# A change to a kernel

A Trainium2 kernel in raw Bass. Each change is traced through the code before it is run; then its result is given, and at the end why.

## The inputs

From the reference program:

~~~python
kernel_name = 'mk_gps_d2_gnn_r8_24d7ae'
~~~

The reference program's inputs, by name, type and shape:

~~~text
x: float32 [1250, 768]
src: int32 [40000]
dst: int32 [40000]
edge_weight: float32 [40000]
L0_gnn_W1: float32 [768, 768]
L0_gnn_a_src1: float32 [8, 96]
L0_gnn_a_dst1: float32 [8, 96]
L0_gnn_b1: float32 [768]
L0_gnn_W2: float32 [768, 768]
L0_gnn_a_src2: float32 [1, 768]
L0_gnn_a_dst2: float32 [1, 768]
L0_gnn_b2: float32 [768]
L0_mix_W_qkv: float32 [2304, 768]
L0_mix_W_proj: float32 [768, 768]
L0_mix_b_proj: float32 [768]
L0_ffn_Wg: float32 [768, 8]
L0_ffn_W1: float32 [8, 768, 384]
L0_ffn_b1: float32 [8, 384]
L0_ffn_W2: float32 [8, 384, 768]
L0_ffn_b2: float32 [8, 768]
L1_gnn_Wd: float32 [768, 24]
L1_gnn_bd: float32 [24]
L1_gnn_Wu: float32 [24, 768]
L1_gnn_bu: float32 [768]
L1_gnn_W1: float32 [768, 256]
L1_gnn_b1: float32 [256]
L1_gnn_W2: float32 [256, 768]
L1_gnn_b2: float32 [768]
L1_mix_w_qkv: float32 [768, 2304]
L1_mix_w_proj: float32 [768, 768]
L1_mix_ln_in_g: float32 [768]
L1_mix_ln_in_b: float32 [768]
L1_mix_ln_out_g: float32 [768]
L1_mix_ln_out_b: float32 [768]
L1_ffn_w1: float32 [256, 768, 16]
L1_ffn_w2: float32 [768, 256, 16]
~~~

## The kernel

This version passes the check below. Parts that the changes do not touch are left out, as marked.

~~~python
from contextlib import ExitStack
import concourse.bass as bass
from concourse import mybir
ALU = mybir.AluOpType
ACT = mybir.ActivationFunctionType
AXX = mybir.AxisListType.X
F32 = mybir.dt.float32
I32 = mybir.dt.int32
BF16 = mybir.dt.bfloat16
FP16 = mybir.dt.float16
STAGE = 99
NODES, D, EDGES = 1250, 768, 40000
P = 128
TILE = 125
NT = NODES // TILE
KT = D // P
HALF = D // 2
HEADS, HC = 8, D // 8
FH, FD = 12, 64
EXP, DF = 8, 384
# ... lines 21 to 25 left out
SPLINE_H = 8.0 / 13.0
FAR = -1.0e30
COLS = [(0, 312), (624, 313)]
ET = -(-EDGES // P)
WIN = 32
NB = 40
NODES_P = WIN * NB
TB = EDGES * WIN // NODES // P
PRE = 4
SPREAD = 16
CHUNKS = -(-ET // SPREAD)
ECOLS = PRE + 3 * P
KINDS = 4
RING = 8
# ... lines 40 to 45 stand in the diff
        packets[key] = len(packets)
    def piece(*key):
        pieces[key] = len(pieces)
        return key
    def used(*keys):
        for k in keys:
            last[k] = len(packets) - 1
    def transposes(s):
        for i in range(NT):
            packet("T", s, i)
# ... lines 56 to 89 left out
            packet("agg", h - 1)
    transposes("x2")
    token_major("h2", ("gW2", 0), ("gW2", 1))
    packet("srow2", 0)
    packet("srow2", 1)
    for w in range(2):
        packet("drow2", w, 0)
# ... lines 97 to 118 stand in the diff
        packet("ad", n)
    for k in range(KT):
        for n in range(2):
            packet("ah", k, n)
    w = piece("cW1")
    for i in range(NT):
        packet("cg", i)
# ... lines 126 to 153 left out
def build(nc: bass.Bass, A, out):
    packets, pieces, last = make_plan()
    with ExitStack() as ctx:
        def sem(name):
            return ctx.enter_context(nc.semaphore(name))
        R_ACC, R_XT, R_CT, R_AA, R_H, R_WS = 7680, 7500, 7680, 12800, 7760, 7680
        arena = ctx.enter_context(nc.sbuf_tensor("arena", [P, R_ACC + R_XT + R_CT + R_AA + R_H + R_WS], F32))
        small = ctx.enter_context(nc.sbuf_tensor("small", [P, 2080], F32))
        ps = ctx.enter_context(nc.psum_tensor("ps", [P, 4, 1024], F32))
# ... lines 163 to 165 left out
        xt_r = region(R_ACC, R_XT)
        ct_r = region(R_ACC + R_XT, R_CT)
        aa_r = region(R_ACC + R_XT + R_CT, R_AA)
        h_r = region(R_ACC + R_XT + R_CT + R_AA, R_H)
        ws_r = region(R_ACC + R_XT + R_CT + R_AA + R_H, R_WS)
        acc = acc_r.rearrange("p (t d) -> p t d", t=NT)[0:TILE]
        xT = xt_r[:, 0:KT * NODES].rearrange("p (k n) -> p k n", k=KT)
        H = h_r[0:TILE, 0:NT * D].rearrange("p (t d) -> p t d", t=NT)
# ... lines 174 to 178 left out
        ident = cut(128)
# ... lines 180 to 183 left out
        stdv = cut(NT)[0:TILE]
# ... lines 185 to 192 left out
        rz = cut(NT)[0:TILE]
# ... lines 194 to 198 left out
        eb1 = cut(EXP * 3).rearrange("p (e f) -> p e f", e=EXP)
# ... lines 200 to 204 left out
        onesc = cut(1)
        eo = [0]
# ... lines 207 to 220 left out
        zero16 = ecut(256).bitcast(BF16)
# ... lines 222 to 225 left out
        WA = aa_r[0:TILE, :].rearrange("p (t n) -> p t n", t=NT)
# ... lines 227 to 234 left out
        H769 = h_r[0:TILE, 0:NT * (D + 1)].rearrange("p (t c) -> p t c", t=NT)
        negA = aa_r[0:TILE, 0:6250].bitcast(BF16).rearrange("p (t n) -> p t n", t=NT)
        negX = xt_r[0:TILE, 0:6250].bitcast(BF16).rearrange("p (t n) -> p t n", t=NT)
        dummy = aa_r[0:TILE, 6300:6300 + 625].bitcast(BF16)
        arow = aa_r[0:TILE, 7000:7000 + 2 * D].rearrange("p (w d) -> p w d", w=2)
        prod = aa_r[0:TILE, 8560:8560 + 2 * D].rearrange("p (w d) -> p w d", w=2)
        srow = aa_r[0:TILE, 10200:10200 + 2500].rearrange("p (b n) -> p b n", b=2)
# ... lines 242 to 256 stand in the diff
        wd = ws_r[:, 4700:4700 + KT * RANK].rearrange("p (k r) -> p k r", k=KT)
        G1 = xt_r[0:TILE, 0:NT * HID].rearrange("p (t c) -> p t c", t=NT)
        G2 = xt_r[0:TILE, 2560:2560 + NT * HID].rearrange("p (t c) -> p t c", t=NT)
        agT = ct_r[:, 2560:2560 + 2 * NODES].rearrange("p (k n) -> p k n", k=2)
        gtmp = ct_r[0:TILE, 0:NT * HID].rearrange("p (t c) -> p t c", t=NT)
        hin = aa_r[0:TILE, 0:NT * D].rearrange("p (t d) -> p t d", t=NT)
        vK = aa_r[0:TILE, 0:NT * D].rearrange("p (t d) -> p t d", t=NT)
# ... lines 264 to 274 left out
        wslot = [ws_r[:, 2304 * n:2304 * n + 2304] for n in range(3)]
# ... lines 276 to 286 left out
        packet_ready = sem("packet_ready")
# ... lines 288 to 293 left out
        def ev(name):
            if name not in events:
                events[name] = sem("ev_" + name)
            return events[name]
        def slot(g):
            return ps[:, g % 4, :]
# ... lines 300 to 305 left out
        def banks(g, w):
            return slot(g).rearrange("p (b n) -> p b n", b=2)[:, :, 0:w]
        class Tally:
            def __init__(self, engine, semaphore):
                self.engine, self.semaphore, self.n = engine, semaphore, 0
            def step(self, ins):
                ins.then_inc(self.semaphore, 1)
                self.n += 1
                return ins
            def settle(self):
                self.engine.wait_ge(self.semaphore, self.n)
        def take(engine, *key):
            g = packets[key]
            engine.wait_ge(packet_ready, g + 1)
            return g
        def give(ins, g):
            ins.then_inc(slot_free[g % 4], 1)
        def gone(engine, *key):
            g = packets[key]
            for q in range(max(0, g - 3), g + 1):
                engine.wait_ge(slot_free[q % 4], q // 4 + 1)
        def emptied(engine, *key):
            g = packets[key]
            engine.wait_ge(slot_free[g % 4], g // 4 + 1)
        block = ctx.enter_context(nc.Block())
        @block.sync
        def _(sp):
            def load(dst, src, name):
                sp.dma_start(dst, src, allow_slow_non_contiguous=(name == "cols")).then_inc(ev(name), 16)
            sp.wait_ge(ev("raw_filled"), 1)
            for a, t in enumerate((A["src"], A["dst"], A["edge_weight"])):
                t = t.bitcast(F32) if a < 2 else t
                full = t[0:2 * P * P].rearrange("(r p e) -> p r e", r=2, p=P)
# ... lines 339 to 348 left out
            def square(t, lo):
                return t[:, lo:lo + HALF].rearrange("(k p) n -> p k n", p=P)
# ... lines 351 to 353 left out
                  "vWp": (A["L1_mix_w_proj"], 0)}
            order = sorted(pieces, key=pieces.get)
            def send(key):
                n = pieces[key]
                if n >= 3:
                    sp.wait_ge(packet_ready, last[order[n - 3]] + 1)
                name = key[0]
# ... lines 361 to 371 stand in the diff
                elif name == "cW2":
# ... lines 373 to 379 stand in the diff
            sp.wait_ge(ev("rowb_used"), 1)
            load(rowb[0:TILE], A["L0_gnn_b2"].partition_broadcast(TILE), "rowb")
            sp.wait_ge(ev("mo_done"), 1)
            load(arow[:, 0, :], A["L0_gnn_a_src1"].rearrange("h c -> (h c)").partition_broadcast(TILE), "arow")
            load(arow[:, 1, :], A["L0_gnn_a_dst1"].rearrange("h c -> (h c)").partition_broadcast(TILE), "arow")
            for key in order[8:10]:
                send(key)
            sp.wait_ge(ev("rowb_used"), 2)
            load(rowb[0:TILE], A["L0_gnn_b1"].partition_broadcast(TILE), "rowb")
            sp.wait_ge(ev("neg_done"), 1)
            sp.dma_start(A["spill_n"], negA).then_inc(ev("spill"), 16)
            sp.wait_ge(packet_ready, packets["T", "x2", NT - 1] + 1)
            for key in order[10:12]:
                send(key)
            load(arow[:, 0, :], A["L0_gnn_a_src2"].rearrange("h c -> (h c)").partition_broadcast(TILE), "arow")
            load(arow[:, 1, :], A["L0_gnn_a_dst2"].rearrange("h c -> (h c)").partition_broadcast(TILE), "arow")
# ... lines 396 to 412 stand in the diff
            for key in (("cW1",), ("cW2",)):
                send(key)
            sp.wait_ge(ev("rowb_used"), 4)
            load(rowb[0:TILE], A["L1_gnn_b2"].partition_broadcast(TILE), "rowb")
            for key in order:
                if key[0] in ("vWk", "vWv", "vWq", "vWp"):
# ... lines 419 to 422 left out
            for key in order:
                if key[0] == "kW1":
                    n = pieces[key]
                    if n >= 3:
                        if order[n - 3][0] == "kW1":
                            c, b = order[n - 3][1:]
                            sp.wait_ge(ev("s1_mm"), c * NCP + b * 8 + 8)
                        else:
                            sp.wait_ge(packet_ready, last[order[n - 3]] + 1)
# ... lines 432 to 436 left out
                    if key == ("kW1", 0, 0):
                        sp.wait_ge(packet_ready, packets["T", "x4", NT - 1] + 1)
# ... lines 439 to 441 left out
            sp.wait_ge(ev("s1_mm"), (KT - 1) * NCP)
            for q in (2, 3, 4):
                lone(q)
            sp.wait_ge(ev("basis"), KT * NCP)
# ... lines 446 to 449 left out
            sp.wait_ge(packet_ready, packets["s1", 1, 1] + 1)
# ... lines 451 to 453 left out
            for i in range(NT):
                sp.wait_ge(ev("final"), i + 1)
                sp.dma_start(outv[:, i, :], acc[:, i, :]).then_inc(ev("out"), 16)
            sp.wait_ge(ev("out"), 16 * NT)
        @block.gpsimd
        def _(pool):
# ... lines 460 to 464 left out
            pool.memset(onesc, 1.0).then_inc(ev("raw_filled"), 1)
            own.step(pool.affine_select(out=ident, in_=ident, compare_op=ALU.not_equal, fill=1.0, base=0,
                                        pattern=[[-1, P]], channel_multiplier=1))
            own.settle()
            own.step(pool.tensor_copy(ident16, ident))
            own.step(pool.iota(iota_src, [[1, NODES]], base=0, channel_multiplier=0,
                               allow_small_or_imprecise_dtypes=True))
            own.step(pool.iota(iota_b, [[1, WIN]], base=0, channel_multiplier=0,
                               allow_small_or_imprecise_dtypes=True))
            own.step(pool.iota(hi_row[:, 0:376], [[WIN, 47], [0, 8]], base=WIN, channel_multiplier=0,
                               allow_small_or_imprecise_dtypes=True))
            own.step(pool.iota(centre, [[-2, NCP]], base=15, channel_multiplier=0,
                               allow_small_or_imprecise_dtypes=True))
# ... lines 478 to 481 left out
            pool.tensor_scalar(centre, centre, 0.5, 0.0, ALU.mult, ALU.add).then_inc(ev("consts"), 1)
# ... lines 483 to 489 left out
            def unstage(b, par, done):
# ... lines 491 to 494 left out
                pool.tensor_tensor(k[:, :, 3, :], k[:, :, 3, :], k[:, :, 2, :], ALU.add).then_inc(ev("unst_b"), 1)
                pool.wait_ge(ev("unst_b"), done + 1)
                pool.wait_ge(ev("unst_a"), done + 1)
                pool.tensor_tensor(WA[:, :, c], k[:, :, 3, :], k[:, :, 1, :], ALU.add).then_inc(ev("unstaged"), 1)
            with pool.Fori(0, NB // 2) as bp:
                for par in range(2):
                    unstage(bp * 2 + par, par, bp * 2 + par)
            pool.wait_ge(ev("unstaged"), NB + 2)
            for i in range(NT):
                own.step(pool.tensor_tensor(WA[:, i, i * TILE:i * TILE + TILE], WA[:, i, i * TILE:i * TILE + TILE],
# ... lines 505 to 510 stand in the diff
                g = packets[key]
                if g >= 4:
                    pe.wait_ge(slot_free[g % 4], g // 4)
                return g
            def ready(ins):
                ins.then_inc(packet_ready, 1)
            def weights(*key):
                n = pieces[key]
                pe.wait_ge(piece_in[n % 3], arrived(n))
                return wslot[n % 3]
            pe.wait_ge(ev("consts"), 1)
# ... lines 522 to 527 left out
            pe.matmul(ps[0:1, 3, 0:1], flagf[:, 0:1], onesc, start=True, stop=True).then_inc(ev("flag_sum"), 1)
# ... lines 529 to 540 left out
            def open_block(par, b):
                pe.wait_ge(ev("staged"), b + 1)
                for q in range(3):
                    pe.matmul(ps[0:TILE, 2 * par + q // 2, 512 * (q % 2):512 * (q % 2) + (512 if q < 2 else 256)],
                              zero16[:, 0:TILE], zero16[:, 0:512 if q < 2 else 256], start=True, stop=False,
                              skip_group_check=True)
# ... lines 547 to 564 left out
            def transposes(s, src, event):
                for i in range(NT):
                    pe.wait_ge(ev(event), i + 1)
                    g = take_slot("T", s, i)
                    for k in range(KT):
                        o = slot(g)[:, 512 * (k // 3) + TILE * (k % 3):512 * (k // 3) + TILE * (k % 3) + TILE]
                        mm = pe.transpose(o, src[:, i, k * P:k * P + P], ident[0:TILE, 0:TILE])
                    ready(mm)
# ... lines 573 to 583 left out
            def columns(g, n, rows, terms):
                lo, w = COLS[n]
                for b in range(2):
                    for t, (stat, mov) in enumerate(terms):
                        mm = pe.matmul(slot(g)[0:rows, 512 * b:512 * b + w], stat,
                                       mov[:, lo + b * w:lo + b * w + w],
                                       start=(t == 0), stop=(t == len(terms) - 1))
                return mm
# ... lines 592 to 668 left out
            broadcast_row([("drow2", 0, 0), ("drow2", 0, 1)], lambda i: gD1[:, i, 0:1])
            broadcast_row([("drow2", 1, 0), ("drow2", 1, 1)], lambda i: gD2[:, i, 0:1])
            pe.wait_ge(ev("A_in"), HEADS * NT + NT)
            for j in range(NT):
                g = take_slot("agg2", j)
                for b, (lo, w) in enumerate(((0, 385), (385, 384))):
                    for i in range(NT):
# ... lines 676 to 689 stand in the diff
                g = take_slot("cwT", n)
                for i in range(5):
                    mm = pe.transpose(slot(g)[0:EXP, 512 * (i // 4) + TILE * (i % 4):512 * (i // 4) + TILE * (i % 4) + TILE],
                                      cw[:, 5 * n + i, :], ident[0:TILE, 0:TILE])
                ready(mm)
            gone(pe, "cwT", 1)
            for i in range(NT):
                g = take_slot("eb", i)
                for b in range(2):
# ... lines 699 to 719 stand in the diff
            pe.wait_ge(ev("wa_back"), 16)
            g = take_slot("deg")
            for j in range(NT):
                for i in range(NT):
                    mm = pe.matmul(slot(g)[0:TILE, j:j + 1], WA[:, i, j * TILE:j * TILE + TILE], onesc[0:TILE],
                                   start=(i == 0), stop=(i == NT - 1))
            ready(mm)
            pe.wait_ge(ev("wd"), 32)
            for n in range(2):
                g = take_slot("ad", n)
                ready(columns(g, n, RANK, [(wd[:, k, :], xT[:, k, :]) for k in range(KT)]))
# ... lines 731 to 784 left out
            for f in range(KT * NCP):
# ... lines 786 to 789 left out
                for o in range(2):
                    for n in range(2):
                        g = packets["s1", o, n]
                        lo, wd_ = COLS[n]
# ... lines 794 to 815 left out
        def _(act):
            own = Tally(act, act_step)
            def leave(g, dst, src, func=ACT.Copy, **kw):
                give(act.activation(dst, src, func, **kw), g)
            act.wait_ge(ev("flag"), 1)
            flag = act.value_load(flagi[0:1, 0:1], min_val=0, max_val=EDGES)
            def stage_block(par, b, tiles):
                act.wait_ge(ev("unstaged"), b + 1)
                act.wait_ge(ev("tiles_done"), (b + 1) * tiles + CREDIT)
                src = ps[0:TILE, 2 * par:2 * par + 2, :].rearrange("p s n -> p (s n)")[:, 0:NT * P]
# ... lines 826 to 836 left out
            def root():
                norms[0] += 1
                act.wait_ge(ev("var"), norms[0])
                act.activation(stdv, stdv, ACT.Sqrt).then_inc(ev("std"), 1)
            def transposed(s):
                for i in range(NT):
                    g = take(act, "T", s, i)
                    dst = xT[:, :, i * TILE:i * TILE + TILE].rearrange("p (b k) n -> p b k n", b=2)
                    leave(g, dst, banks(g, 375).rearrange("p b (k n) -> p b k n", k=3))
            def rows(dst, *keys):
                g = take(act, *keys[0])
                leave(g, dst[:, 0:1000].rearrange("p (b n) -> p b n", b=2), banks(g, 500)[0:TILE])
# ... lines 849 to 854 stand in the diff
                g = take(act, "mk", i)
                if i >= 2:
                    gone(act, "mk", i - 2)
                act.activation(tE[0:TILE, i % 2, 0:D].rearrange("p (b n) -> p b n", b=2),
                               banks(g, HALF)[0:TILE], ACT.Exp).then_inc(ev("exp_in"), 1)
            for i in range(NT):
                g = take(act, "mv", i)
# ... lines 862 to 922 left out
                exponentials(HEADS * NT + i, i, 0, drow[:, 0], None)
            root()
            transposed("xf")
            act.wait_ge(ev("pshift"), 1)
            act.activation(pr, pr, ACT.Exp).then_inc(ev("pexp"), 1)
            for n in range(2):
# ... lines 929 to 942 stand in the diff
            act.activation(dinv, dinv, ACT.Sqrt).then_inc(ev("deg_root"), 1)
            for n in range(2):
                g = take(act, "ad", n)
                lo, w = COLS[n]
                leave(g, uT[:, lo:lo + 2 * w].rearrange("p (b n) -> p b n", b=2), banks(g, w)[0:RANK],
                      ACT.Relu, bias=bd_c[0:RANK])
            for f in range(2):
                for n in range(2):
                    g = take(act, "cb", f, n)
                    lo, w = COLS[n]
# ... lines 953 to 972 left out
            act.wait_ge(ev("consts"), 1)
            for q in range(KT * 4):
# ... lines 975 to 984 left out
                act.activation(kb_[e], kv_[e], ACT.Relu, bias=onesc, scale=-1.0).then_inc(ev("dist"), 1)
# ... lines 986 to 990 left out
            for n in range(2):
                g = take(act, "s1", 0, n)
                lo, w = COLS[n]
# ... lines 994 to 996 left out
            for i in range(NT):
                if i >= 1:
                    act.wait_ge(ev("basis2"), 4 * i)
                for r in range(4):
                    own.step(act.activation(ts[:, 250 * r:250 * r + 250].rearrange("p (c n) -> p c n", c=2),
                                            h1T[:, :, i * TILE:i * TILE + TILE], ACT.Identity,
                                            bias=centre[:, 6 + r:7 + r], scale=1.0 / SPLINE_H))
# ... lines 1004 to 1010 left out
                act.activation(tb, tv, ACT.Relu, bias=onesc, scale=-1.0).then_inc(ev("dist2"), 1)
# ... lines 1012 to 1017 left out
        def _(dve):
            own = Tally(dve, dve_step)
            def chain(ins):
                own.step(ins)
                own.settle()
# ... lines 1023 to 1038 left out
            dve.wait_ge(ev("consts"), 1)
            lo, hi = PRE, PRE + ET
# ... lines 1041 to 1045 left out
            dve.tensor_reduce(flagf[:, 0:1], viol[:, lo:hi], AXX, ALU.add).then_inc(ev("viol"), 1)
# ... lines 1047 to 1050 left out
            def destinations(par, col, count, free, b):
# ... lines 1052 to 1058 left out
                for k in range(3):
                    ins = dve.tensor_tensor(oh_dst[:, par, :, 1 + k, :], oh_dst[:, par, :, 0, :],
# ... lines 1061 to 1063 left out
            def sources(col, tile0):
                for u in range(SPREAD):
                    dve.wait_ge(ev("tiles_done"), tile0 + (u + 1 - RING + CREDIT))
                    dve.tensor_scalar(oh_src[:, u % RING, :], iota_src, src_c[:, bass.ds(col + u, 1)], None,
                                      ALU.is_equal).then_inc(ev("src_hot"), 1)
            def next_block():
                dve.tensor_scalar(iota_b, iota_b, float(WIN), None, ALU.add).then_inc(ev("next_block"), 1)
# ... lines 1071 to 1087 left out
            def layer_norm(s, src, dst):
# ... lines 1089 to 1095 left out
                dve.tensor_scalar(stdv, mv[:, :, 1], LN_EPS, None, ALU.add).then_inc(ev("var"), 1)
# ... lines 1097 to 1099 left out
                for i in range(NT):
                    dve.tensor_scalar(dst[:, i, :], src[:, i, :], mv[:, i, 0:1], rstd[:, i:i + 1],
                                      ALU.subtract, ALU.mult).then_inc(ev("ln_" + s), 1)
            def two(a):
                return a.rearrange("p (b n) -> p b n", b=2)
            def add_packet(i, *key, scalar=1.0):
                g = take(dve, *key)
                give(dve.scalar_tensor_tensor(out=two(acc[:, i, :]), in0=banks(g, HALF)[0:TILE], scalar=scalar,
                                              in1=two(acc[:, i, :]), op0=ALU.mult, op1=ALU.add), g)
# ... lines 1109 to 1147 left out
            dve.tensor_copy(rz, stdv).then_inc(ev("P_in"), 1)
            for p in range(KT):
                for n in range(2):
                    lo, w = COLS[n]
                    g = take(dve, "mq", p, n)
                    feature_map(g, tE[:, n, 0:2 * w], qT[:, p % 2, lo:lo + 2 * w])
                for n in range(2):
                    lo, w = COLS[n]
# ... lines 1156 to 1169 left out
            dve.tensor_copy(rz, stdv).then_inc(ev("mo_done"), 1)
            attn = [0]
            def logits(hv, nh):
# ... lines 1173 to 1182 left out
                dve.tensor_scalar(alS2[:, :, 0:nh], alS[:, :, 0:nh], SPAN, None, ALU.mult).then_inc(ev("al"), 1)
            def shifts(nh):
# ... lines 1185 to 1191 left out
                dve.scalar_tensor_tensor(out=gD2[:, :, 0:nh], in0=d, scalar=SPAN, in1=m, op0=ALU.mult,
                                         op1=ALU.subtract).then_inc(ev("gD"), 1)
# ... lines 1194 to 1197 left out
            def weigh(n, i):
                dve.wait_ge(ev("E_in"), n + 1)
                chain(dve.tensor_tensor(AT[:, i, :], AT[:, i, :], e2[:, n % 2, :], ALU.max))
                dve.scalar_tensor_tensor(out=AT[:, i, :], in0=AT[:, i, :], scalar=1.0, in1=CT[:, i, 0:NODES],
                                         op0=ALU.min, op1=ALU.mult).then_inc(ev("A_in"), 1)
# ... lines 1203 to 1206 left out
            for j in range(NT):
                for q in range(3):
                    g = take(dve, "neg", j, q)
                    n = 4 if q < 2 else 2
                    src = slot(g)[0:TILE, 0:252].bitcast(FP16).rearrange("p (i n) -> p i n", i=4)[:, 0:n, 0:TILE]
                    dst = negA[:, j, 500 * q:500 * q + TILE * n].rearrange("p (i n) -> p i n", i=n)
                    give(dve.tensor_scalar(dst, src, 0.0, FAR, ALU.is_equal, ALU.mult), g)
            gone(dve, "neg", NT - 1, 2)
            dve.tensor_copy(rz, stdv).then_inc(ev("neg_done"), 1)
            for h in range(HEADS):
# ... lines 1217 to 1220 left out
                dve.tensor_copy(rz, stdv).then_inc(ev("smx"), 1)
            shifts(HEADS)
            def aggregate(h):
# ... lines 1224 to 1228 left out
                for b in range(2):
                    ins = dve.tensor_tensor(O[:, 5 * b:5 * b + 5, h * HC:h * HC + HC], v[:, b, :, 0:HC],
# ... lines 1231 to 1243 left out
            for i in range(NT):
                dve.tensor_tensor(O[:, i, :], O[:, i, :], rowb[0:TILE], ALU.add).then_inc(ev("elu_b"), 1)
            dve.wait_ge(ev("elu_b"), NT)
            dve.tensor_copy(rz, stdv).then_inc(ev("rowb_used"), 1)
            for i in range(NT):
                dve.wait_ge(ev("elu_e"), i + 1)
                chain(dve.tensor_scalar(O[:, i, :], O[:, i, :], 0.0, -1.0, ALU.max, ALU.add))
                dve.scalar_tensor_tensor(out=O[:, i, :], in0=aa_r[0:TILE, D * (i % 2):D * (i % 2) + D], scalar=1.0,
                                         in1=O[:, i, :], op0=ALU.min, op1=ALU.add).then_inc(ev("ln_x2"), 1)
# ... lines 1253 to 1263 left out
            for j in range(NT):
# ... lines 1265 to 1267 left out
                chain(dve.reciprocal(rz[:, j:j + 1], rz[:, j:j + 1]))
                own.step(dve.scalar_tensor_tensor(out=acc[:, j, 0:385], in0=slot(g)[0:TILE, 0:385],
                                                  scalar=rz[:, j:j + 1], in1=acc[:, j, 0:385],
                                                  op0=ALU.mult, op1=ALU.add))
                give(dve.scalar_tensor_tensor(out=acc[:, j, 385:D], in0=slot(g)[0:TILE, 512:512 + 383],
                                              scalar=rz[:, j:j + 1], in1=acc[:, j, 385:D],
                                              op0=ALU.mult, op1=ALU.add), g)
# ... lines 1275 to 1283 stand in the diff
            dve.wait_ge(ev("pexp"), 1)
            chain(dve.tensor_reduce(rsum, pr, AXX, ALU.add))
            chain(dve.reciprocal(rsum, rsum))
            chain(dve.tensor_tensor(pr, pr, rsum.unsqueeze(2).broadcast_to([TILE, NT, EXP]), ALU.mult))
            chain(dve.memset(rank, 0.0))
            for e in range(EXP):
                for lo, hi, op in ((0, e, ALU.is_gt), (e + 1, EXP, ALU.is_ge)):
                    if lo < hi:
                        o = cmpb[:, :, lo:hi]
# ... lines 1293 to 1311 stand in the diff
            gone(dve, "deg")
            dve.tensor_copy(rz, dinv).then_inc(ev("deg_in"), 1)
            dve.wait_ge(ev("deg_root"), 1)
            chain(dve.reciprocal(dinv, dinv))
            dve.wait_ge(ev("cols"), 16 * 7)
            for k in range(KT):
                for n in range(2):
                    g = take(dve, "ah", k, n)
                    lo, w = COLS[n]
# ... lines 1321 to 1335 left out
            dve.tensor_copy(rz, dinv).then_inc(ev("rowb_used"), 1)
# ... lines 1337 to 1369 left out
            def fold(q):
                dve.wait_ge(ev("dist"), q + 1)
                dve.tensor_scalar(kv_[q % 2], kv_[q % 2], 2.0, -2.0, ALU.min, ALU.add).then_inc(ev("pieces2"), 1)
            def vacant(f):
                before = {0: 5, 1: 5, 2: 2, 3: 3}[f % 4]
                if f - before >= 0:
                    dve.wait_ge(ev("s1_mm"), f - before + 1)
# ... lines 1377 to 1381 left out
            for q in range(KT * 4):
# ... lines 1383 to 1391 left out
                masked(feat[place(f)], x, (r - 5.5) * SPLINE_H, ALU.is_lt, pulse).then_inc(ev("basis"), 1)
                vacant(f + 1)
                masked(feat[place(f + 1)], x, (r + 2.5) * SPLINE_H, ALU.is_ge, pulse).then_inc(ev("basis"), 1)
# ... lines 1395 to 1400 left out
                masked(feat[place(f + 2)], x, (r - 1.5) * SPLINE_H, ALU.is_lt, inner).then_inc(ev("basis"), 1)
                dve.wait_ge(ev("basis"), f + 3)
                masked(inner, x, (r - 1.5) * SPLINE_H, ALU.is_ge, inner).then_inc(ev("basis"), 1)
            for n in range(2):
                g = take(dve, "s1", 1, n)
                lo, w = COLS[n]
                give(dve.tensor_scalar(two(h1T[:, 1, lo:lo + 2 * w]), banks(g, w), -1.0 / 6.0, None, ALU.mult), g)
            def finish(i):
# ... lines 1409 to 1411 left out
                dve.tensor_copy(rz, dinv).then_inc(ev("final"), 1)
            for i in range(NT):
                fs = tfeat[i % 2]
                dve.wait_ge(ev("dist2"), i + 1)
                dve.tensor_scalar(tv, tv, 2.0, -2.0, ALU.min, ALU.add).then_inc(ev("pieces3"), 1)
# ... lines 1417 to 1423 left out
                masked(fs[0], ts, -4.0, ALU.is_lt, tnq).then_inc(ev("basis2"), 1)
                masked(fs[1], ts, 4.0, ALU.is_ge, tnq).then_inc(ev("basis2"), 1)
                chain(masked(fs[3], tw, 4.0, ALU.is_lt, tnq))
                masked(fs[2], ts, 0.0, ALU.is_lt, fs[3]).then_inc(ev("basis2"), 1)
                dve.wait_ge(ev("basis2"), 4 * i + 3)
                masked(fs[3], ts, 0.0, ALU.is_ge, fs[3]).then_inc(ev("basis2"), 1)
# ... lines 1430 to 1439 left out
def kernel(**inputs):
# ... lines 1441 to 1445 left out
    arrays, A = {}, {}
# ... lines 1447 to 1449 left out
    for n, a in laid.items():
        arrays[f"in_{n}_dram"] = a
        A[n] = nc.dram_tensor(f"in_{n}_dram", a.shape, _mybir.dt.from_np(a.dtype), kind="ExternalInput").ap()
    A["spill_w"] = nc.dram_tensor("spill_w", (TILE, NT, NODES_P), F32).ap()
    A["spill_n"] = nc.dram_tensor("spill_n", (TILE, NT, NODES), BF16).ap()
# ... lines 1455 to 1458 left out
~~~

## The check

Each version is built for the chip and then run in the instruction-level simulator with its race detector on. The run must end, and the outputs must be finite and agree with the reference within bounds. A version can fail by a data race, a semaphore race, a deadlock, NaN or inf, wrong values, a read of memory that it has not written, or a refusal by the build. The simulator fills memory that was never written with NaN and refuses most reads of bytes that still belong to an earlier tile.

## Change 1, to the kernel above

~~~diff
--- before.py
+++ after.py
@@ -40,6 +40,9 @@
 CREDIT = 32
 FRING = 6
 ORDER = (0, 3, 1, 2)
+TAU = 256
+NTAU = (2 * NODES + EXP * (TAU - 1)) // TAU
+FULL = -(-NODES // TAU)
 def make_plan():
     packets, pieces, last = {}, {}, {}
     def packet(*key):
@@ -97,22 +100,26 @@
         packet("drow2", w, 1)
     for j in range(NT):
         packet("agg2", j)
-    transposes("xf")
-    packet("logit")
+    for i in range(NT):
+        packet("T", "xf", i)
+        if i >= 1:
+            packet("logit", i - 1)
+    packet("logit", NT - 1)
+    packet("prefix")
     packet("cwT", 0)
     packet("cwT", 1)
     for i in range(NT):
         packet("eb", i)
-    for e in range(EXP):
-        w = piece("eW1", e)
+    packet("sT", 0, 0)
+    packet("sT", 0, 1)
+    for t in range(NTAU):
         for f in range(3):
-            for n in range(2):
-                packet("eh", e, f, n)
-        used(w)
-        w = piece("eW2", e)
-        for i in range(NT):
-            packet("eo", e, i)
-        used(w)
+            packet("sh", t, f)
+        if t + 1 < NTAU:
+            packet("sT", t + 1, 0)
+            packet("sT", t + 1, 1)
+        for h in range(2):
+            packet("so", t, h)
     transposes("x3")
     packet("deg")
     for n in range(2):
@@ -242,15 +249,45 @@
         drow = xt_r[0:TILE, 0:5000].rearrange("p (b w n) -> p b w n", b=2, w=2)
         e2 = xt_r[0:TILE, 5000:7500].rearrange("p (b n) -> p b n", b=2)
         O = ws_r[0:TILE, 0:NT * D].rearrange("p (t d) -> p t d", t=NT)
-        hT = aa_r[:, 0:7500].rearrange("p (b f n) -> p b f n", b=2, f=3)
-        wg = aa_r[:, 7600:7648].rearrange("p (k e) -> p k e", k=KT)
-        pr = aa_r[0:TILE, 7700:7780].rearrange("p (t e) -> p t e", t=NT)
-        rank = aa_r[0:TILE, 7780:7860].rearrange("p (t e) -> p t e", t=NT)
-        cmpb = aa_r[0:TILE, 7860:7940].rearrange("p (t e) -> p t e", t=NT)
-        cw = aa_r[0:TILE, 7940:8020].rearrange("p (t e) -> p t e", t=NT)
-        rsum = aa_r[0:TILE, 8020:8030]
-        cwT = aa_r[0:EXP, 8100:8100 + NODES]
-        eb2 = aa_r[0:EXP, 9400:9400 + D]
+        ro = [0]
+        def rcut(n):
+            ro[0] += n
+            assert ro[0] <= R_WS
+            return ws_r[:, ro[0] - n:ro[0]]
+        wg = rcut(KT * EXP).rearrange("p (k e) -> p k e", k=KT)
+        pr, rank, cmpb, cw, chosen, posf, ptmp = (rcut(NT * EXP)[0:TILE].rearrange("p (t e) -> p t e", t=NT)
+                                                  for _ in range(7))
+        rsum = rcut(NT)[0:TILE]
+        slotf = rcut(2 * NT)[0:TILE].rearrange("p (k t) -> p k t", k=2)
+        sloti = rcut(2 * NT)[0:TILE].bitcast(I32).rearrange("p (k t) -> p k t", k=2)
+        share = rcut(2 * NT)[0:TILE].rearrange("p (k t) -> p k t", k=2)
+        cwT = rcut(NODES)[0:EXP]
+        eb2 = rcut(D)[0:EXP]
+        before = rcut(P)
+        upto = rcut(EXP * EXP).rearrange("p (e f) -> p e f", e=EXP)
+        sizes = rcut(FULL)
+        taus = rcut(NTAU)
+        full = rcut(EXP * FULL).rearrange("p (e n) -> p e n", e=EXP)
+        ntau = rcut(EXP)
+        sums = rcut(EXP * EXP).rearrange("p (e f) -> p e f", e=EXP)
+        ends = rcut(EXP)
+        begin = rcut(EXP)
+        past = rcut(NTAU * (EXP + 1)).rearrange("p (t e) -> p t e", t=NTAU)
+        isexp = rcut(NTAU * EXP).rearrange("p (t e) -> p t e", t=NTAU)
+        btmp = rcut(NTAU * EXP).rearrange("p (t e) -> p t e", t=NTAU)
+        b1t = rcut(NTAU * 3).rearrange("p (t f) -> p t f", t=NTAU)
+        eidf = rcut(NTAU)
+        eidi = rcut(NTAU).bitcast(I32)
+        w1s = [aa_r[:, 2304 * n:2304 * n + 2304].rearrange("p (k n) -> p k n", k=KT) for n in range(2)]
+        w2s = [aa_r[:, 4608 + 2304 * n:6912 + 2304 * n].rearrange("p (k n) -> p k n", k=3) for n in range(2)]
+        xs2 = [aa_r[:, 9216 + 1536 * n:10752 + 1536 * n].rearrange("p (h d) -> p h d", h=2) for n in range(2)]
+        xsT = [ct_r[:, 1536 * n:1536 * n + 1536].rearrange("p (k n) -> p k n", k=KT) for n in range(2)]
+        hTt = [ct_r[:, 3072 + 768 * n:3840 + 768 * n].rearrange("p (f n) -> p f n", f=3) for n in range(2)]
+        yb = [ct_r[:, 4608 + D * n:4608 + D * n + D] for n in range(3)]
+        back = [[H[:, t, :] for t in range(NT)],
+                [xt_r[0:TILE, D * t:D * t + D] for t in range(NT - 1)] + [ct_r[0:TILE, 6912:6912 + D]]]
+        xs_d = nc.dram_tensor("xs_rows", (NTAU * TAU, D), F32).ap()
+        y_d = nc.dram_tensor("y_rows", (NTAU * TAU, D), F32).ap()
         haT = ct_r[:, 0:KT * NODES].rearrange("p (k n) -> p k n", k=KT)
         uT = ws_r[0:RANK, 6000:6000 + NODES]
         wu = ws_r[0:RANK, 5000:5000 + D]
@@ -361,11 +398,6 @@
                 if name in WT:
                     t, lo = WT[name]
                     dst, src = wslot[n % 3].rearrange("p (k n) -> p k n", k=KT), square(t, lo + HALF * key[1])
-                elif name == "eW1":
-                    dst, src = wslot[n % 3].rearrange("p (k n) -> p k n", k=KT), square(A["L0_ffn_W1"][key[1]], 0)
-                elif name == "eW2":
-                    dst = wslot[n % 3].rearrange("p (k n) -> p k n", k=3)
-                    src = A["L0_ffn_W2"][key[1]].rearrange("(k p) n -> p k n", p=P)
                 elif name == "cW1":
                     dst = wslot[n % 3][:, 0:KT * HID].rearrange("p (k n) -> p k n", k=KT)
                     src = A["L1_gnn_W1"].rearrange("(k p) n -> p k n", p=P)
@@ -373,7 +405,11 @@
                     dst = wslot[n % 3][:, 0:2 * D].rearrange("p (k n) -> p k n", k=2)
                     src = A["L1_gnn_W2"].rearrange("(k p) n -> p k n", p=P)
                 sp.dma_start(dst, src).then_inc(piece_in[n % 3], 16)
+            sp.wait_ge(ev("consts"), 1)
+            load(xs_d.rearrange("(p q) (c n) -> p (q c) n", p=P, c=3),
+                 zero16.bitcast(F32).unsqueeze(1).broadcast_to([P, 3 * NTAU * TAU // P, 256]), "xs_zero")
             sp.wait_ge(ev("adj_all"), 1)
+            sp.wait_ge(ev("xs_zero"), 16)
             sp.dma_start(A["spill_w"], WA).then_inc(ev("spill"), 16)
             for key in order[0:8]:
                 send(key)
@@ -396,17 +432,38 @@
             sp.wait_ge(packet_ready, packets["h2", NT - 1] + 1)
             sp.wait_ge(ev("spill"), 32)
             load(negX, A["spill_n"], "neg_back")
-            sp.wait_ge(packet_ready, packets["agg2", NT - 1] + 1)
             load(wg, A["L0_ffn_Wg"].rearrange("(k p) e -> p k e", p=P), "wg")
             load(eb2, A["L0_ffn_b2"], "wg")
-            ffn = [k for k in order if k[0] in ("eW1", "eW2")]
-            for key in ffn:
-                send(key)
-            sp.wait_ge(packet_ready, packets["eo", EXP - 1, NT - 1] + 1)
+            sp.wait_ge(packet_ready, packets["agg2", NT - 1] + 1)
+            def expert(t):
+                e = sp.value_load(eidi[0:1, t:t + 1], min_val=0, max_val=EXP - 1)
+                if t >= 2:
+                    sp.wait_ge(packet_ready, packets["sh", t - 2, 2] + 1)
+                sp.dma_start(w1s[t % 2], A["L0_ffn_W1"][bass.ds(e, 1)].rearrange("e (k p) n -> p (e k) n", p=P))\
+                    .then_inc(ev(f"w1_{t % 2}"), 16)
+                if t >= 2:
+                    sp.wait_ge(packet_ready, packets["so", t - 2, 1] + 1)
+                sp.dma_start(w2s[t % 2], A["L0_ffn_W2"][bass.ds(e, 1)].rearrange("e (k p) n -> p (e k) n", p=P))\
+                    .then_inc(ev(f"w2_{t % 2}"), 16)
+            def dispatched(t):
+                if t >= 2:
+                    sp.wait_ge(packet_ready, packets["sT", t - 2, 1] + 1)
+                sp.dma_start(xs2[t % 2], xs_d[t * TAU:t * TAU + TAU].rearrange("(h p) d -> p h d", p=P))\
+                    .then_inc(ev(f"xs_{t % 2}"), 16)
+            sp.wait_ge(ev("map"), 1)
+            expert(0)
+            sp.wait_ge(ev("scattered"), 16 * 2 * NT)
+            dispatched(0)
+            dispatched(1)
+            for t in range(1, NTAU):
+                expert(t)
+                if t + 1 < NTAU:
+                    dispatched(t + 1)
+            sp.wait_ge(packet_ready, packets["so", NTAU - 1, 1] + 1)
             load(wd, A["L1_gnn_Wd"].rearrange("(k p) r -> p k r", p=P), "wd")
             load(wu, A["L1_gnn_Wu"], "wd")
-            gone(sp, "eo", EXP - 1, NT - 1)
-            load(WA, A["spill_w"], "wa_back")
+            load(WA[0:120], A["spill_w"][0:120], "wa_back")
+            load(WA[120:TILE], A["spill_w"][120:TILE], "wa_back")
             sp.wait_ge(ev("rowb_used"), 3)
             load(rowb[0:TILE, 0:HID], A["L1_gnn_b1"].partition_broadcast(TILE), "rowb")
             sp.wait_ge(packet_ready, packets["ah", KT - 1, 1] + 1)
@@ -505,6 +562,36 @@
                                             ident[0:TILE, 0:TILE], ALU.add))
             own.settle()
             pool.memset(flagf[0:1, 2:3], 0.0).then_inc(ev("adj_all"), 1)
+            pool.wait_ge(packet_ready, packets["h2", NT - 1] + 1)
+            own.step(pool.memset(before, 1.0))
+            own.step(pool.memset(upto, 1.0))
+            own.step(pool.iota(sizes, [[TAU, FULL]], base=0, channel_multiplier=0,
+                               allow_small_or_imprecise_dtypes=True))
+            own.step(pool.iota(taus, [[1, NTAU]], base=0, channel_multiplier=0,
+                               allow_small_or_imprecise_dtypes=True))
+            own.step(pool.memset(past[:, :, 0:1], 1.0))
+            own.settle()
+            own.step(pool.affine_select(out=before, in_=before, compare_op=ALU.is_gt, fill=0.0, base=0,
+                                        pattern=[[1, P]], channel_multiplier=-1))
+            own.settle()
+            pool.affine_select(out=upto, in_=upto, compare_op=ALU.is_ge, fill=0.0, base=0,
+                               pattern=[[1, EXP], [-1, EXP]], channel_multiplier=0).then_inc(ev("tables"), 1)
+            pool.wait_ge(ev("slots"), 1)
+            pool.wait_ge(ev("ln_xf"), NT)
+            for t in range(NT):
+                for k in range(2):
+                    pool.indirect_dma_start(out=xs_d, out_offset=bass.IndirectOffsetOnAxis(ap=sloti[:, k, t:t + 1], axis=0),
+                                            in_=H[:, t, :], in_offset=None).then_inc(ev("scattered"), 16)
+            for n in range(2 * NTAU):
+                emptied(pool, "so", n // 2, n % 2)
+                pool.dma_start(y_d[n * P:n * P + P], yb[n % 3]).then_inc(ev(f"y_out{n % 3}"), 16)
+            for q in range(3):
+                pool.wait_ge(ev(f"y_out{q}"), 16 * len(range(q, 2 * NTAU, 3)))
+            for t in range(NT):
+                for k in range(2):
+                    pool.indirect_dma_start(out=back[k][t], out_offset=None, in_=y_d,
+                                            in_offset=bass.IndirectOffsetOnAxis(ap=sloti[:, k, t:t + 1], axis=0))\
+                        .then_inc(ev(f"back{t}"), 16)
         @block.tensor
         def _(pe):
             def take_slot(*key):
@@ -676,14 +763,36 @@
                         mm = pe.matmul(slot(g)[0:TILE, 512 * b:512 * b + w], AT[:, i, j * TILE:j * TILE + TILE],
                                        H769[:, i, lo:lo + w], start=(i == 0), stop=(i == NT - 1))
                 ready(mm)
-            transposes("xf", H, "ln_xf")
-            gone(pe, "T", "xf", NT - 1)
+            def logit(i):
+                emptied(pe, "T", "xf", i)
+                g = take_slot("logit", i)
+                for k in range(KT):
+                    mm = pe.matmul(slot(g)[0:TILE, 0:EXP], xT[:, k, i * TILE:i * TILE + TILE], wg[:, k, :],
+                                   start=(k == 0), stop=(k == KT - 1))
+                ready(mm)
             pe.wait_ge(ev("wg"), 32)
-            g = take_slot("logit")
-            for i in range(NT):
+            for i in range(NT):
+                pe.wait_ge(ev("ln_xf"), i + 1)
+                g = take_slot("T", "xf", i)
                 for k in range(KT):
-                    mm = pe.matmul(slot(g)[0:TILE, 8 * i:8 * i + 8], xT[:, k, i * TILE:i * TILE + TILE], wg[:, k, :],
-                                   start=(k == 0), stop=(k == KT - 1))
+                    o = slot(g)[:, 512 * (k // 3) + TILE * (k % 3):512 * (k // 3) + TILE * (k % 3) + TILE]
+                    mm = pe.transpose(o, H[:, i, k * P:k * P + P], ident[0:TILE, 0:TILE])
+                ready(mm)
+                if i >= 1:
+                    logit(i - 1)
+            logit(NT - 1)
+            pe.wait_ge(ev("tables"), 1)
+            pe.wait_ge(ev("chosen"), 1)
+            g = take_slot("prefix")
+            ones = onesc[0:TILE].broadcast_to([TILE, P])
+            pe.matmul(slot(g)[0:TILE, 0:NT * EXP], before[0:TILE, 0:TILE], chosen.rearrange("p t e -> p (t e)"),
+                      start=True, stop=False, skip_group_check=True)
+            for i in range(NT - 1):
+                pe.matmul(slot(g)[0:TILE, EXP * (i + 1):EXP * NT], ones[:, 0:TILE],
+                          chosen[:, i:i + 1, :].broadcast_to([TILE, NT - 1 - i, EXP]),
+                          start=False, stop=(i == NT - 2), skip_group_check=True)
+            for i in range(NT):
+                mm = pe.matmul(slot(g)[:, 512:512 + EXP], ones, chosen[:, i, :], start=(i == 0), stop=(i == NT - 1))
             ready(mm)
             pe.wait_ge(ev("cw"), 1)
             for n in range(2):
@@ -699,21 +808,36 @@
                     mm = pe.matmul(slot(g)[0:TILE, 512 * b:512 * b + HALF], cwT[:, i * TILE:i * TILE + TILE],
                                    eb2[:, b * HALF:b * HALF + HALF], start=True, stop=True)
                 ready(mm)
-            for e in range(EXP):
-                w = weights("eW1", e).rearrange("p (k n) -> p k n", k=KT)
+            def turned(t):
+                pe.wait_ge(ev(f"xs_{t % 2}"), 16 * (t // 2 + 1))
+                for h in range(2):
+                    g = take_slot("sT", t, h)
+                    for k in range(KT):
+                        mm = pe.transpose(slot(g)[:, 512 * (k // 3) + P * (k % 3):512 * (k // 3) + P * (k % 3) + P],
+                                          xs2[t % 2][:, h, k * P:k * P + P], ident)
+                    ready(mm)
+            turned(0)
+            for t in range(NTAU):
+                pe.wait_ge(ev(f"w1_{t % 2}"), 16 * (t // 2 + 1))
+                emptied(pe, "sT", t, 0)
+                emptied(pe, "sT", t, 1)
                 for f in range(3):
-                    for n in range(2):
-                        g = take_slot("eh", e, f, n)
-                        ready(columns(g, n, P, [(w[:, k, f * P:f * P + P], xT[:, k, :]) for k in range(KT)]))
-                w = weights("eW2", e).rearrange("p (k n) -> p k n", k=3)
-                gone(pe, "eh", e, 2, 1)
-                for i in range(NT):
-                    g = take_slot("eo", e, i)
+                    g = take_slot("sh", t, f)
+                    for k in range(KT):
+                        mm = pe.matmul(slot(g)[:, 0:TAU], w1s[t % 2][:, k, f * P:f * P + P], xsT[t % 2][:, k, :],
+                                       start=(k == 0), stop=(k == KT - 1))
+                    ready(mm)
+                if t + 1 < NTAU:
+                    turned(t + 1)
+                pe.wait_ge(ev(f"w2_{t % 2}"), 16 * (t // 2 + 1))
+                for f in range(3):
+                    emptied(pe, "sh", t, f)
+                for h in range(2):
+                    g = take_slot("so", t, h)
                     for b in range(2):
                         for f in range(3):
-                            mm = pe.matmul(slot(g)[0:TILE, 512 * b:512 * b + HALF],
-                                           hT[:, e % 2, f, i * TILE:i * TILE + TILE],
-                                           w[:, f, b * HALF:b * HALF + HALF], start=(f == 0), stop=(f == 2))
+                            mm = pe.matmul(slot(g)[:, 512 * b:512 * b + HALF], hTt[t % 2][:, f, h * P:h * P + P],
+                                           w2s[t % 2][:, f, b * HALF:b * HALF + HALF], start=(f == 0), stop=(f == 2))
                     ready(mm)
             transposes("x3", H, "ln_x3")
             gone(pe, "T", "x3", NT - 1)
@@ -849,6 +973,7 @@
                 g = take(act, *keys[1])
                 leave(g, dst[:, 1000:1250], slot(g)[0:TILE, 0:250])
             root()
+            act.wait_ge(ev("xs_zero"), 16)
             transposed("xn")
             act.wait_ge(ev("spill"), 16)
             for i in range(NT):
@@ -929,14 +1054,19 @@
                 g = take(act, "cwT", n)
                 own.step(act.activation(cwT[:, 625 * n:625 * n + 500], slot(g)[0:EXP, 0:500], ACT.Copy))
                 leave(g, cwT[:, 625 * n + 500:625 * n + 625], slot(g)[0:EXP, 512:637])
-            act.wait_ge(ev("cols"), 16 * 7)
-            for e in range(EXP):
+            def turned(t):
+                for h in range(2):
+                    g = take(act, "sT", t, h)
+                    leave(g, xsT[t % 2][:, :, h * P:h * P + P].rearrange("p (b k) n -> p b k n", b=2),
+                          banks(g, HALF).rearrange("p b (k n) -> p b k n", k=3))
+            turned(0)
+            act.wait_ge(ev("b1t"), 1)
+            for t in range(NTAU):
                 for f in range(3):
-                    for n in range(2):
-                        g = take(act, "eh", e, f, n)
-                        lo, w = COLS[n]
-                        leave(g, hT[:, e % 2, f, lo:lo + 2 * w].rearrange("p (b n) -> p b n", b=2), banks(g, w),
-                              ACT.Relu, bias=eb1[:, e, f:f + 1])
+                    g = take(act, "sh", t, f)
+                    leave(g, hTt[t % 2][:, f, :], slot(g)[:, 0:TAU], ACT.Relu, bias=b1t[:, t, f:f + 1])
+                if t + 1 < NTAU:
+                    turned(t + 1)
             root()
             transposed("x3")
             act.wait_ge(ev("deg_in"), 1)
@@ -1275,9 +1405,10 @@
             gone(dve, "agg2", NT - 1)
             own.settle()
             layer_norm("xf", acc, H)
-            g = take(dve, "logit")
-            give(dve.tensor_copy(pr, slot(g)[0:TILE, 0:80].rearrange("p (t e) -> p t e", t=NT)), g)
-            gone(dve, "logit")
+            for i in range(NT):
+                g = take(dve, "logit", i)
+                give(dve.tensor_copy(pr[:, i, :], slot(g)[0:TILE, 0:EXP]), g)
+            gone(dve, "logit", NT - 1)
             chain(dve.tensor_reduce(rsum, pr, AXX, ALU.max))
             dve.tensor_tensor(pr, pr, rsum.unsqueeze(2).broadcast_to([TILE, NT, EXP]), ALU.subtract)\
                .then_inc(ev("pshift"), 1)
@@ -1293,19 +1424,57 @@
                         chain(dve.tensor_tensor(o, pr[:, :, e:e + 1].broadcast_to([TILE, NT, hi - lo]),
                                                 pr[:, :, lo:hi], op))
                         chain(dve.tensor_tensor(rank[:, :, lo:hi], rank[:, :, lo:hi], o, ALU.add))
+            dve.tensor_scalar(chosen, rank, 1.5, None, ALU.is_lt).then_inc(ev("chosen"), 1)
             chain(dve.scalar_tensor_tensor(out=cw, in0=rank, scalar=1.5, in1=pr, op0=ALU.is_lt, op1=ALU.mult))
             chain(dve.tensor_reduce(rsum, cw, AXX, ALU.add))
             chain(dve.reciprocal(rsum, rsum))
             dve.tensor_tensor(cw, cw, rsum.unsqueeze(2).broadcast_to([TILE, NT, EXP]), ALU.mult)\
                .then_inc(ev("cw"), 1)
-            dve.wait_ge(ev("cw"), 1)
+            g = take(dve, "prefix")
+            counts = slot(g)[:, 512:512 + EXP]
+            chain(dve.tensor_tensor(full, counts.unsqueeze(2).broadcast_to([P, EXP, FULL]),
+                                    sizes.unsqueeze(1).broadcast_to([P, EXP, FULL]), ALU.is_gt))
+            chain(dve.tensor_reduce(ntau, full, AXX, ALU.add))
+            chain(dve.tensor_tensor(sums, ntau.unsqueeze(1).broadcast_to([P, EXP, EXP]), upto, ALU.mult))
+            chain(dve.tensor_reduce(ends, sums, AXX, ALU.add))
+            chain(dve.tensor_tensor(begin, ends, ntau, ALU.subtract))
+            give(dve.scalar_tensor_tensor(out=posf, in0=begin[0:TILE].unsqueeze(1).broadcast_to([TILE, NT, EXP]),
+                                          scalar=float(TAU), in1=slot(g)[0:TILE, 0:NT * EXP].rearrange("p (t e) -> p t e", t=NT),
+                                          op0=ALU.mult, op1=ALU.add), g)
+            gone(dve, "prefix")
+            for k in range(2):
+                chain(dve.scalar_tensor_tensor(out=ptmp, in0=rank, scalar=float(k), in1=posf, op0=ALU.is_equal,
+                                               op1=ALU.mult))
+                chain(dve.tensor_reduce(slotf[:, k, :], ptmp, AXX, ALU.add))
+            dve.tensor_copy(sloti, slotf).then_inc(ev("slots"), 1)
+            chain(dve.tensor_tensor(past[:, :, 1:EXP + 1], ends.unsqueeze(1).broadcast_to([P, NTAU, EXP]),
+                                    taus.unsqueeze(2).broadcast_to([P, NTAU, EXP]), ALU.is_le))
+            chain(dve.tensor_reduce(eidf, past[:, :, 1:EXP + 1], AXX, ALU.add))
+            chain(dve.tensor_scalar(eidf, eidf, EXP - 1.0, None, ALU.min))
+            dve.tensor_copy(eidi, eidf).then_inc(ev("map"), 1)
+            chain(dve.tensor_tensor(isexp, past[:, :, 0:EXP], past[:, :, 1:EXP + 1], ALU.subtract))
+            dve.wait_ge(ev("cols"), 16 * 7)
+            for f in range(3):
+                chain(dve.tensor_tensor(btmp, isexp, eb1[:, :, f].unsqueeze(1).broadcast_to([P, NTAU, EXP]), ALU.mult))
+                chain(dve.tensor_reduce(b1t[:, :, f], btmp, AXX, ALU.add))
+            for k in range(2):
+                chain(dve.scalar_tensor_tensor(out=ptmp, in0=rank, scalar=float(k), in1=cw, op0=ALU.is_equal,
+                                               op1=ALU.mult))
+                chain(dve.tensor_reduce(share[:, k, :], ptmp, AXX, ALU.add))
+            dve.tensor_copy(rz, stdv).then_inc(ev("b1t"), 1)
             for i in range(NT):
                 add_packet(i, "eb", i)
+            for n in range(2 * NTAU):
+                g = take(dve, "so", n // 2, n % 2)
+                if n >= 3:
+                    dve.wait_ge(ev(f"y_out{n % 3}"), 16 * (n // 3))
+                give(dve.tensor_copy(two(yb[n % 3]), banks(g, HALF)), g)
             gone(dve, "eb", NT - 1)
-            for e in range(EXP):
-                for i in range(NT):
-                    add_packet(i, "eo", e, i, scalar=cw[:, i, e:e + 1])
-                gone(dve, "eo", e, NT - 1)
+            for t in range(NT):
+                dve.wait_ge(ev(f"back{t}"), 32)
+                for k in range(2):
+                    chain(dve.scalar_tensor_tensor(out=acc[:, t, :], in0=back[k][t], scalar=share[:, k, t:t + 1],
+                                                   in1=acc[:, t, :], op0=ALU.mult, op1=ALU.add))
             layer_norm("x3", acc, H)
             g = take(dve, "deg")
             give(dve.tensor_copy(dinv, slot(g)[0:TILE, 0:NT]), g)
~~~

### Trace

1. Hunks in diff order.
 - Constants TAU=256, NTAU=(2500+2040)//256=17, FULL=5.
 - Plan: packets logit(i), prefix, sT, sh and so replace eh/eo; the eW pieces go.
 - Buffers: rcut in ws_r; w1s, w2s, xs2 in aa_r; xsT, hTt, yb in ct_r; back in h_r, xt_r and ct_r; DRAM xs_d and y_d.
 - SP: eW cases removed, xs_zero load, earlier wg/eb2 load, expert/dispatched, WA reload split in two.
 - Pool: tables, scatter, y stores, gathers.
 - PE: per-tile logit, prefix, routed FFN.
 - ACT: xs_zero wait, turned, sh evacuation.
 - DVE: routing arithmetic, yb copies, combine.

2. Bounds. rcut adds 48, 560, 10, 60, 1250 and 768 (2696 so far), then 128, 64, 5, 17, 40, 8, 64, 16, 153, 136, 136, 51 and 34, ending at 3548 of 7680. In aa_r the last xs2 ends at 10752+1536=12288 of 12800. In ct_r, xsT ends at 3072, hTt at 4608, yb at 6912, and the last back tile at exactly 7680. The nine xt_r tiles end at 6912 of 7500. `wd` starts at 4700, above rcut. The totals fit.

3. Is ws_r free when Pool and SP fill rcut? Both wait for packet `h2, NT-1`; O was transposed before h2, and the gW2 slots were read by h2's matmuls. The later piece cW1 is index 12 and goes to wslot[0] after `ah`, which follows x3 and so the combine. Nothing printed reads ws_r in between.

4. xs_d zeroing: 4352 rows over 128 partitions is 34 rows, times 3 is 102 blocks of 256, equal to `3 * NTAU * TAU // P`. The source zero16 is 256 fp32 words wide. SP waits for xs_zero before the spill, and ACT waits for it before `transposed("xn")`. The initialisation of zero16 is among lines left out. Padding rows hold zeros, and the 34 y stores cover all of y_d before the gathers.

5. Prefix: the first matmul has start=True over columns 0:80; later ones add to 8(i+1):80 with start=False, in one bank. The counts start their own group at column 512, the slot's second bank. No first matmul clears the other's bits, which matches the Trainium skill's PSUM page, where the zero region is one 2 KiB bank. DVE reads one PSUM operand per instruction (`counts` with sizes, the prefix with begin), which is legal.

6. Routing values: `upto` keeps f<=e, so ends is the cumulative tile count; `eidf` counts ends<=tau and is capped at 7. The position is 256*begin plus the prefix, unique per expert. At most (2500+8*255)//256=17 tiles arise. The slots therefore stay below 4352 and never repeat within a scatter.

7. SP against PE for deadlock. Trip t=0: expert(0), dispatched(0) and dispatched(1) need no reuse. SP t=1: expert(1), then dispatched(2) waits for sT(0,1). t=2: expert(2) waits for sh(0,2) and so(0,1). PE runs sT0, sh0, sT1, so0, sh1, sT2, so1. so0 needs w2 of 0 and sT1 needs xs 1, both already issued. At t=16 SP waits for so(14,1), and PE reaches it using data of tiles up to 15. No cycle appears.

8. Reuse: ACT writes xsT[(t+1)%2] only after sT(t+1) is ready, and PE matmuls complete in program order, so sh(t-1) has finished. hTt[t%2] is written after sh(t), later than so(t-2). For yb, n=3 waits for y_out0>=16, and n=33 waits for 16*11=176, the eleven earlier stores. Pool stores after `emptied`. Each y_out semaphore has one DMA in flight.

9. Shared DMA semaphores. `scattered` is waited at 16*20=320, its total. Each `back{t}` receives two gathers and is waited at 32. `wg` receives two loads and is waited at 32. w1, w2 and xs are split by parity, with reuse gated on PE packets. These waits count every increment that can be outstanding.

10. WA reload. SP now has
 `load(WA[0:120], A["spill_w"][0:120], "wa_back")`
 `load(WA[120:TILE], A["spill_w"][120:TILE], "wa_back")`.
 `load` ends in `.then_inc(ev(name), 16)`, so the total becomes 32. The reader's line is untouched by the diff: `pe.wait_ge(ev("wa_back"), 16)`, followed at once by the `deg` matmuls over `WA[:, i, ...]`, all 125 partitions.

11. Does SP queue order make 16 mean the first load, or both? The Trainium skill's DMA page says completion is not FIFO per issuing engine, and that two DMAs in flight on one semaphore can fill one another's count. No wait lies between the two loads. The first covers 120 partitions (15 engines), the second 5. Either load's increments, or a mixture, can carry the count to 16.

12. Could another wait order the second load before PE reads? PE earlier waited for `ln_x3` and the x3 slots, which come from DVE and ACT; none of the printed waits there is on wa_back. The following `wd` wait comes after the deg matmuls, and the wd loads were issued before WA anyway. The rowb load follows on SP, with no printed wait on wa_back. Nothing printed closes it. Long elapsed time before deg may let both land in practice, so values could be right, but no ordering is established.

13. Remaining removal: DVE no longer waits for `cw` before share reads cw. Between them stand many chained DVE instructions, each settled on dve_step, later on the same strict FIFO engine, and `gone(dve, "prefix")`. That is a weaker concern than step 10. The removed `gone(sp, "eo", ...)` protected cw and eb2 in aa_r, which now live in ws_r, so the WA reload does not touch them.

14. Weighing: the wa_back wait of 16 against two unordered increments of 16 holds on every schedule. It is an ambiguous wait first; the unordered read of WA[120:125] behind it is the data-race face of the same fault. As the wait precedes the matmul, the forecast is a semaphore race, with a data race as the nearest alternative.

Verdict before the run: it fails with a semaphore race (chance of passing: 6 in 100).

### Result

The version failed with a semaphore race.

~~~text
SemaphoreRace: PE (I-5849) waits for semaphore $135 ev_wa_back >= 16, which can be met by SP (I-437) (incremented it to 16) and also by SP (I-438) (incremented it to 32): on hardware the wait may pass after either.
~~~

## Trying a fix

Step 10 found it: PE (I-5849) waits for 16 on $135 `ev_wa_back`, while the split loads, SP I-437 and I-438, bring it to 16 and 32. The repair must count both loads. Only the reader's count is stale, so it becomes 32 and the split stays.

~~~diff
--- before.py
+++ after.py
@@ -842,5 +842,5 @@
             transposes("x3", H, "ln_x3")
             gone(pe, "T", "x3", NT - 1)
-            pe.wait_ge(ev("wa_back"), 16)
+            pe.wait_ge(ev("wa_back"), 32)
             g = take_slot("deg")
             for j in range(NT):
~~~

At 32 every increment of `wa_back` in the printed code is counted, so neither load can stand in for the other, and `deg` reads all 125 partitions after both have landed. Both loads are issued after the last `so` packet without waiting for `deg`, so no deadlock arises. The paired loads `wg`, `wd` and each `back` already wait for their totals. The remaining risk is a fault hidden behind this one, such as the dropped wait for `cw`. Chance of passing: 90 in 100.

The patched version passed the check.

The run confirms that waiting for both loads' full total clears the race and that no second fault stops the check; the patched version was not run on a chip. It cures the fault and keeps the split. PE now waits for the second load as well, which `deg` needs because it reads all 125 partitions. The other hunks ran only together, so none of them is proven alone.

## Why change 1 failed

The rule is that a wait may not be met by an increment it did not mean to stop at, unless that one is ordered after the wait or after the counted ones. The two loads have neither order. Before the change a single load gave exactly 16, so the unchanged wait was sound. A chip could be harmed: `deg` could read bytes of `WA` not yet reloaded (not run).

The trace in hindsight. The forecast was right. Steps 10 and 11 decided it.

Step 3, "Nothing printed reads ws_r in between": the `ad` matmuls read `wd` and the routing code reads the rcut buffers, both in ws_r.

Step 13, "protected cw and eb2 in aa_r": `gone(sp, "eo", ...)` was needed for DVE's reads, hence cw; eb2's reader, PE, was already covered by the removed `packet_ready` wait on `eo`.

Step 4 rested on left-out lines for zero16, and ACT's wait stands before `transposed("xn")`, not before `transposes("xn")`. Step 14 names only `WA[120:125]` as read without order, but since either load or a mixture can meet the wait (step 11), bytes of `WA[0:120]` can be missing too.

The result settles the `wa_back` wait. The dropped `cw` wait of step 13, called weaker, stands in the patched version, which the simulator accepted; the chip is not run.

To carry over. When one DMA is split into several on the same semaphore, recount the total and check that each reader's wait, even in an unchanged line, asks for the full sum. A lower count is sound only where the increments that it leaves out are ordered after the wait or after those that it counts, and the reader does not need their bytes.
